# A change to a kernel

A Trainium2 kernel in raw Bass. Each change is traced through the code before it is run; then its result is given, and at the end why.

## The inputs

The reference program's inputs, by name, type and shape:

~~~text
x: float32 [16, 512, 256]
adj: float32 [16, 512, 512]
L0_gnn_W1: float32 [256, 256]
L0_gnn_b1: float32 [256]
L0_gnn_W2: float32 [256, 256]
L0_gnn_b2: float32 [256]
L0_gnn_W3: float32 [256, 256]
L0_gnn_b3: float32 [256]
L1_gnn_Wq: float32 [256, 256]
L1_gnn_bq: float32 [256]
L1_gnn_Wk: float32 [256, 256]
L1_gnn_bk: float32 [256]
L1_gnn_Wv: float32 [256, 256]
L1_gnn_bv: float32 [256]
L1_gnn_Wo: float32 [256, 256]
L1_gnn_bo: float32 [256]
~~~

## The kernel

This version passes the check below. Parts that the changes do not touch are left out, as marked.

~~~python
from contextlib import ExitStack
import numpy as np
import concourse.bass as bass
from concourse import mybir
F32 = mybir.dt.float32
F32R = mybir.dt.float32r
ALU = mybir.AluOpType
ACT = mybir.ActivationFunctionType
P = 128
HEADS = 8
EPS = 1e-5
ADJ_T, AX, H1, S2, H2, S3, OUT3, X_T, K0, Q0, V, K1, Q1 = 0, 4, 6, 8, 10, 12, 14, 18, 20, 21, 22, 24, 25
JOBS = 26
JOB_BANKS = 3
BANK = [(j + (j >= X_T)) % JOB_BANKS for j in range(JOBS)]
PARTS = [2 if j in (AX, AX + 1, H2, H2 + 1) else 1 for j in range(JOBS)]
PLAN = {
    0: [(0, 0), (1, 0)], 1: [(2, 0), (3, 0)],
    2: [(AX, 0)], 3: [(AX, 1)], 5: [(AX + 1, 0)], 6: [(AX + 1, 1)],
    7: [(H1, 0)], 8: [(H1 + 1, 0)],
    10: [(S2, 0)], 11: [(S2 + 1, 0)],
    12: [(H2, 0)], 14: [(H2, 1)], 15: [(H2 + 1, 0)], 16: [(H2 + 1, 1)],
    18: [(S3, 0)], 19: [(S3 + 1, 0)],
    20: [(OUT3, 0)], 21: [(OUT3 + 1, 0)], 22: [(OUT3 + 2, 0)], 23: [(OUT3 + 3, 0)],
    25: [(X_T, 0), (X_T + 1, 0)],
    26: [(K0, 0)], 27: [(Q0, 0)], 28: [(V, 0)], 29: [(V + 1, 0)], 30: [(K1, 0)], 31: [(Q1, 0)],
}
assert [x for i in sorted(PLAN) for x in PLAN[i]] == [(j, k) for j in range(JOBS) for k in range(PARTS[j])]
RELU_JOBS = (H1, H1 + 1, H2, H2 + 1)
VECTOR_ONLY = (*range(OUT3, X_T), V, V + 1)
SCALAR_JOBS = [j for j in range(JOBS) if j not in VECTOR_ONLY]
EXP_LAG, TRANSPOSE_LAG = 1, 4
RINV_LAG, PV_LAG, CTX_LAG, WO_LAG, Y2_LAG, STATS2_LAG, NORM2_LAG = 6, 9, 9, 10, 11, 11, 12
NORM1_LAG = 1
SPLIT_X_SLOTS, LO_OF_X_SLOTS = (9, 13), (11, 14, 17, 18)
RESIDUAL_SLOTS, X_WITH_BIAS_SLOTS = (6, 10, 12, 15), (25, 26, 27, 29)
DRAIN_SLOTS = NORM2_LAG - 3
def gcn_attention_kernel(nc, x, adj, W1, b1, W2, b2, W3, b3, Wq, bq, Wk, bk, Wv, bv, Wo, bo, out):
    B, N, F = x.shape
    NT, FC = N // P, F // P
    DH = F // HEADS
    GROUP = P // DH
    GROUPS = HEADS // GROUP
    SLOTS = HEADS * NT
    STEPS = SLOTS // GROUP
    TERMS = P // DH
    assert (NT, FC, DH, GROUP, GROUPS, TERMS) == (4, 2, 32, 4, 2, 4)
    SCORE_SCALE = 2.0 * DH ** -0.5
    STACK_DMAS = 2 * TERMS
    MASKED = 4
    ACT_COPIES = 3
# ... lines 52 to 54 left out
    with ExitStack() as ctx:
        def sb(name, shape, dt=F32):
            return ctx.enter_context(nc.sbuf_tensor(name, shape, dt))
        def sem(name):
            return ctx.enter_context(nc.semaphore(name))
        ident = sb("ident", [P, P])
# ... lines 61 to 83 left out
        w_gcn = [sb(f"w_gcn_{k}", [P, 3, FC, F], F32R) for k in "hl"]
        w_qkv = [sb(f"w_qkv_{k}", [P, 3, FC, F], F32R) for k in "hl"]
        w_o = sb("w_o", [P, FC, F])
        b_cols = sb("b_cols", [P, 4, FC])
        b_rows = sb("b_rows", [P, 3, F])
# ... lines 89 to 101 left out
        minus_half = sb("minus_half", [P, 2])
        staged = probsT[:, :, :, :].rearrange("p a h n -> p (a h n)")[:, 0:7 * FC * F]\
            .rearrange("p (w c f) -> p w c f", w=7, c=FC)
        b_staged = masked[0:2 * FC, :, 0:P]
        b_by_feature = masked[0:2 * FC, 0, P:2 * P]
        def ps(name):
            return ctx.enter_context(nc.psum_tensor(name, [P, N], F32))
        score_ps = [ps("score0"), ps("score1")]
        turn_ps = [ps("turn0"), ps("turn1")]
        ctx_ps = ps("ctx_ps")
        ctx_acc, rinv_ps, wo_ps = ctx_ps[:, 0:P], ctx_ps[:, P:2 * P], ctx_ps[:, 2 * P:2 * P + F]
        job_ps = [ps(f"job{k}") for k in range(JOB_BANKS)]
        w_loaded = sem("w_loaded")
        ident_zero, ident_ready = sem("ident_zero"), sem("ident_ready")
        b_ordered = sem("b_ordered")
        w_turned, w_hi, w_ready = sem("w_turned"), sem("w_hi"), sem("w_ready")
        x_loaded, adj_loaded = sem("x_loaded"), sem("adj_loaded")
        mask_loaded = [sem(f"mask_loaded{t}") for t in range(NT)]
        stack_ready = [sem(f"stack_ready{g}") for g in range(GROUPS)]
        v_ready = [sem(f"v_ready{g}") for g in range(GROUPS)]
        out_stored = [sem(f"out_stored{k}") for k in range(2)]
        x_hi, x_lo, xb_ready, res_ready = sem("x_hi"), sem("x_lo"), sem("xb_ready"), sem("res_ready")
        job_made, job_hi, job_done = sem("job_made"), sem("job_hi"), sem("job_done")
        hid_hi = sem("hid_hi")
        stats1_ready, mv1_ready = sem("stats1_ready"), sem("mv1_ready")
        ve1_ready, rstd1_ready, xn_ready = sem("ve1_ready"), sem("rstd1_ready"), sem("xn_ready")
        scores_made, masked_ready, shift_ready = sem("scores_made"), sem("masked_ready"), sem("shift_ready")
        probs_ready, turned = sem("probs_ready"), sem("turned")
        copied_act, copied_dve = sem("copied_act"), sem("copied_dve")
        rinv_raw, rinv_ready, pv_made, rinvT_ready, ctx_ready = (
            sem("rinv_raw"), sem("rinv_ready"), sem("pv_made"), sem("rinvT_ready"), sem("ctx_ready"))
        wo_made, y2_ready, stats2_ready, mv2_ready = (
            sem("wo_made"), sem("y2_ready"), sem("stats2_ready"), sem("mv2_ready"))
        ve2_ready, rstd2_ready, out_ready = sem("ve2_ready"), sem("rstd2_ready"), sem("out_ready")
        def exists(graph):
            b, off = graph
            return not isinstance(b, int) or 0 <= b + off < B
        def due(graph, per_graph, count):
            b, off = graph
            n = b * per_graph + (off * per_graph + count)
            return None if isinstance(n, int) and n <= 0 else n
        def held(eng, value):
            return eng.to_reg(value) if value is not None and not isinstance(value, int) else value
        def ago(b, slot, lag):
            return ((b, 0), slot - lag) if slot >= lag else ((b, -1), slot - lag + SLOTS)
        def iterations(eng, iteration, last_looped):
            iteration(-1)
            iteration(0)
            with eng.Fori(1, last_looped + 1) as b:
                iteration(b)
            for b in range(last_looped + 1, B):
                iteration(b)
            iteration(B)
        def slots(b):
            return range(DRAIN_SLOTS if isinstance(b, int) and b == B else SLOTS)
        def jobs_in(slot):
            return [j for j, part in PLAN.get(slot, []) if part == PARTS[j] - 1]
        def last_in_bank(j):
            return max(k if k < j else k - JOBS for k in range(JOBS) if k != j and BANK[k] == BANK[j])
        def scalar_count(j):
            return sum(k <= j for k in SCALAR_JOBS)
        def act_copies(slot):
            return ACT_COPIES * (slot // GROUP) + min(slot % GROUP, ACT_COPIES)
        def split_target(j):
            if j < AX:
                return [t[:, j, :] for t in adjT]
            if j < H1:
                return [t[:, (j - AX) * N:(j - AX + 1) * N] for t in prod]
            if S2 <= j < H2:
                return [t[:, (j - S2) * N:(j - S2 + 1) * N] for t in prod]
            if S3 <= j < OUT3:
                return [t[:, (j - S3) * N:(j - S3 + 1) * N] for t in prod]
            if X_T <= j < K0:
                return [t[:, j - X_T, :] for t in hids]
            raise ValueError(j)
        block = ctx.enter_context(nc.Block())
        @block.sync
        def _(sp):
            for n, w in enumerate((W1, W2, W3, Wq, Wk, Wv, Wo)):
                sp.dma_start(staged[:, n, :, :], w.rearrange("(c p) f -> p c f", p=P)).then_inc(w_loaded, 16)
            sp.dma_start(x_in[:], x_v[0]).then_inc(x_loaded, 16)
            sp.dma_start(adj_in[:], adj_v[0]).then_inc(adj_loaded, 16)
            for n, v in enumerate((b1, b2, bq, bk)):
                sp.dma_start(b_staged[FC * (n % 2):FC * (n % 2 + 1), n // 2, :], v.rearrange("(c p) -> c p", p=P)).then_inc(w_loaded, 16)
            for n, v in enumerate((b3, bv, bo)):
                sp.dma_start(b_rows[:, n, :], v.partition_broadcast(P)).then_inc(w_loaded, 16)
            def load_adj(b):
                if exists((b, 2)):
                    n = held(sp, due((b, 1), JOBS, ADJ_T + NT))
                    sp.wait_ge(ident_ready, 1)
                    sp.wait_ge(job_made, n)
                    sp.dma_start(adj_in[:], adj_v[b + 2]).then_inc(adj_loaded, 16)
            def load_x(b):
                if exists((b, 3)):
                    for used in (x_lo, xb_ready):
                        n = held(sp, due((b, 2), NT, NT))
                        sp.wait_ge(ident_ready, 1)
                        sp.wait_ge(used, n)
                    sp.dma_start(x_in[:], x_v[b + 3]).then_inc(x_loaded, 16)
            def load_mask(b, t):
                if exists((b, 1)):
                    if (n := held(sp, due((b, 0), SLOTS, SLOTS - (NT - 1 - t) * GROUP))) is not None:
                        sp.wait_ge(ident_ready, 1)
                        sp.wait_ge(masked_ready, n)
                    sp.dma_start(mask[:, t, :], adj_v[b + 1, :, t, :]).then_inc(mask_loaded[t], 16)
            def stack_group(b, g, t):
                if exists((b, 1)):
                    n = held(sp, due((b, 1), JOBS, {"k": (K0, K1), "q": (Q0, Q1)}[t][g] + 1))
                    sp.wait_ge(ident_ready, 1)
                    sp.wait_ge(job_done, n)
                    if (n := held(sp, due((b, 0), SLOTS, SLOTS // GROUPS * (g + 1)))) is not None:
                        sp.wait_ge(ident_ready, 1)
                        sp.wait_ge(scores_made, n)
                    for term in range(TERMS):
# ... lines 216 to 219 left out
            def copy_v(b, g):
                if exists((b, 1)):
                    n = held(sp, due((b, 1), JOBS, V + 2))
                    sp.wait_ge(ident_ready, 1)
                    sp.wait_ge(job_done, n)
                    if (n := held(sp, due((b, 0), STEPS, NT * (g + 1)))) is not None:
                        sp.wait_ge(ident_ready, 1)
                        sp.wait_ge(pv_made, n)
                    cols = slice(g * P, (g + 1) * P)
                    sp.dma_start(v_use[:, :, cols], v_new[:, :, cols]).then_inc(v_ready[g], 16)
            def store(graph, t):
                if exists(graph):
                    b, off = graph
                    n = held(sp, due(graph, NT, t + 1))
                    sp.wait_ge(ident_ready, 1)
                    sp.wait_ge(out_ready, n)
                    sp.dma_start(out_v[b + off, :, t, :], out_sb[:, t % 2, :]).then_inc(out_stored[t % 2], 16)
            def iteration(b):
                load_mask_of_previous = not isinstance(b, int) or b >= 0
                if load_mask_of_previous:
                    stack_group(b - 1, 1, "k")
                    store((b, -1), 1)
                    stack_group(b - 1, 1, "q")
                    load_mask(b - 1, NT - 1)
                    store((b, -1), 2)
                load_adj(b)
                if load_mask_of_previous:
                    copy_v(b - 1, 1)
                    store((b, -1), 3)
                if isinstance(b, int) and b == B:
                    return
                load_mask(b, 0)
                load_mask(b, 1)
                stack_group(b, 0, "k")
                stack_group(b, 0, "q")
                load_mask(b, 2)
                store((b, 0), 0)
                copy_v(b, 0)
                load_x(b)
            load_x(-2)
            iterations(sp, iteration, B - 4)
            for k in range(2):
                n = held(sp, due((B - 1, 0), 16 * NT // 2, 16 * NT // 2))
                sp.wait_ge(ident_ready, 1)
                sp.wait_ge(out_stored[k], n)
        @block.tensor
        def _(pe):
            def three(dst, lhs, rhs, chunks, part=0, parts=1, sources=None):
                for c in range(chunks // parts * part, chunks // parts * (part + 1)):
                    if sources is not None:
                        graph, of_chunk = sources
                        pe.wait_ge(job_done, due(graph, JOBS, of_chunk[c] + 1))
                    for i, j in ((0, 0), (0, 1), (1, 0)):
                        last = pe.matmul(dst, lhs(i, c), rhs(j, c), start=(c == 0 and i + j == 0),
                                         stop=(c == chunks - 1 and i == 1))
                return last
            axT_part = [t[:].rearrange("p (c n) -> p c n", c=FC) for t in prod]
            sup_part = [t[:].rearrange("p (t f) -> p t f", t=NT) for t in prod]
            pe.wait_ge(w_loaded, 16 * 14)
            pe.wait_ge(ident_ready, 1)
            for n, bank in enumerate((*job_ps, score_ps[0])):
                for e in range(FC):
                    for c in range(FC):
                        last = pe.transpose(bank[:, (FC * e + c) * P:(FC * e + c + 1) * P],
                                            staged[:, 3 + n, c, e * P:(e + 1) * P], ident[:])
                last.then_inc(w_turned, 1)
            pe.transpose(score_ps[1][:, 0:2 * FC], b_staged[:, 0, :], ident[0:2 * FC, 0:2 * FC])
            pe.wait_ge(b_ordered, 1)
            pe.transpose(score_ps[1][:, 2 * FC:4 * FC], b_by_feature,
                         ident[0:2 * FC, 0:2 * FC]).then_inc(w_turned, 1)
            def job(b, j, part):
                graph = (b, 1)
                if not exists(graph):
                    return
                bank = job_ps[BANK[j]]
                if part == 0 and (n := due(graph, JOBS, last_in_bank(j) + 1)) is not None:
                    pe.wait_ge(job_done, n)
                if j == ADJ_T:
                    pe.wait_ge(adj_loaded, due(graph, 16, 16))
                by_chunk = {AX: (0, 1, 2, 3), H1: (AX, AX + 1), S2: (H1, H1 + 1), H2: (S2, S2, S2 + 1, S2 + 1),
                            S3: (H2, H2 + 1), OUT3: (S3, S3, S3 + 1, S3 + 1), K0: (X_T, X_T + 1)}.get(j)
                sources = None if by_chunk is None else (graph, by_chunk)
                if j < AX:
                    for t in range(NT):
                        last = pe.transpose(bank[:, t * P:(t + 1) * P],
                                            adj_in[:, t, j * P:(j + 1) * P], ident[:])
                elif j < H1:
                    if j == AX and part == 0:
                        pe.wait_ge(x_hi, due(graph, 2, 2))
                        pe.wait_ge(x_lo, due(graph, NT, NT))
                    f = j - AX
                    last = three(bank[:], lambda i, m: xs[i][:, m, f * P:(f + 1) * P],
                                 lambda i, m: adjT[i][:, m, :], NT, part, PARTS[j], sources)
                elif j < S2:
                    f = j - H1
                    last = three(bank[:], lambda i, c: w_gcn[i][:, 0, c, f * P:(f + 1) * P],
                                 lambda i, c: axT_part[i][:, c, :], FC, sources=sources)
                elif j < H2 or S3 <= j < OUT3:
# ... lines 318 to 349 left out
                if part == PARTS[j] - 1:
                    last.then_inc(job_made, 1)
            def scores(b, i):
                graph = (b, 0)
                if not exists(graph):
                    return
                step, h = divmod(i, GROUP)
                g, t = divmod(step, NT)
                if i % (SLOTS // GROUPS) == 0:
                    pe.wait_ge(stack_ready[g], due(graph, 16 * STACK_DMAS, 16 * STACK_DMAS))
                if (n := due(graph, SLOTS, i - 1)) is not None:
                    pe.wait_ge(masked_ready, n)
                head = GROUP * g + h
                pe.matmul(score_ps[i % 2][:], stack["q"][:, head, t * P:(t + 1) * P],
                          stack["k"][:, head, :], start=True, stop=True).then_inc(scores_made, 1)
            def turn(b, i):
                graph, k = ago(b, i, TRANSPOSE_LAG)
                if not exists(graph):
                    return
                pe.wait_ge(probs_ready, due(graph, SLOTS, k + 1))
                if (k - 2) % GROUP < ACT_COPIES:
                    if (n := due(graph, ACT_COPIES * STEPS, act_copies(k - 1))) is not None:
                        pe.wait_ge(copied_act, n)
                else:
                    if (n := due(graph, STEPS, (k - 1) // GROUP)) is not None:
                        pe.wait_ge(copied_dve, n)
                for c in range(NT):
                    last = pe.transpose(turn_ps[k % 2][:, c * P:(c + 1) * P],
                                        probs[:, k % 4, c * P:(c + 1) * P], ident[:])
                last.then_inc(turned, 1)
            def context(b, i):
                if (i - PV_LAG) % GROUP:
                    return
                graph, k = ago(b, i, PV_LAG)
                if not exists(graph):
                    return
                step = k // GROUP
                g, t = divmod(step, NT)
                pe.wait_ge(copied_act, due(graph, ACT_COPIES * STEPS, ACT_COPIES * (step + 1)))
                pe.wait_ge(copied_dve, due(graph, STEPS, step + 1))
                if t == 0:
                    pe.wait_ge(v_ready[g], due(graph, 16, 16))
                if (n := due(graph, STEPS, step)) is not None:
                    pe.wait_ge(ctx_ready, n)
                if (n := due(graph, NT, max(step - NT, 0))) is not None:
                    pe.wait_ge(y2_ready, n)
                for c in range(NT):
                    for h in range(GROUP):
                        col = g * P + DH * h
                        pe.matmul(ctx_acc[DH * h:DH * (h + 1), :], v_use[:, c, col:col + DH],
                                  probsT[:, step % 2, h, c * P:(c + 1) * P],
                                  start=(c == 0), stop=(c == NT - 1), tile_position=(0, DH * h))
                pe.wait_ge(rinv_ready, due(graph, STEPS, step + 1))
                pe.transpose(rinv_ps, rinv_wide[:], ident[:]).then_inc(pv_made, 1)
            def out_product(b, i):
                if (i - WO_LAG) % GROUP:
                    return
                graph, k = ago(b, i, WO_LAG)
                step = k // GROUP
                g, t = divmod(step, NT)
                if not exists(graph) or g != GROUPS - 1:
                    return
                pe.wait_ge(ctx_ready, due(graph, STEPS, step + 1))
                for e in range(FC):
                    last = pe.matmul(wo_ps, ctxT[:, e, t, :], w_o[:, e, :], start=(e == 0), stop=(e == FC - 1))
                last.then_inc(wo_made, 1)
            def iteration(b):
                for i in slots(b):
                    scores(b, i)
                    turn(b, i)
                    context(b, i)
                    out_first = K0 in jobs_in(i)
                    if out_first:
                        out_product(b, i)
                    for j, part in PLAN.get(i, []):
                        job(b, j, part)
                    if not out_first:
                        out_product(b, i)
            pe.wait_ge(w_ready, 9)
            iterations(pe, iteration, B - 2)
        @block.scalar
        def _(act):
            def copy_turned(b, i):
                graph, k = ago(b, i, TRANSPOSE_LAG)
                step, h = divmod(k, GROUP)
                if not exists(graph) or h >= ACT_COPIES:
                    return
                act.wait_ge(turned, due(graph, SLOTS, k + 1))
                if (n := due(graph, STEPS, step - 1)) is not None:
                    act.wait_ge(pv_made, n)
                act.activation(probsT[:, step % 2, h, :], turn_ps[k % 2][:], ACT.Copy).then_inc(copied_act, 1)
            def exponentials(b, i):
                graph, k = ago(b, i, EXP_LAG)
                if not exists(graph):
                    return
                step, h = divmod(k, GROUP)
                act.wait_ge(shift_ready, due(graph, SLOTS, k + 1))
                if (n := due(graph, SLOTS, k - 3)) is not None:
                    act.wait_ge(turned, n)
                if h == 0 and (n := due(graph, STEPS, step - 1)) is not None:
                    act.wait_ge(rinv_raw, n)
                act.activation(probs[:, k % 4, :], masked[:, k % MASKED, :], ACT.Exp, bias=shift[:, h:h + 1],
                               scale=SCORE_SCALE, accum_out=rowsum[:, step % 2, h:h + 1]).then_inc(probs_ready, 1)
            def job(b, j):
                graph = (b, 1)
                if not exists(graph) or j in VECTOR_ONLY:
                    return
                bank = job_ps[BANK[j]][:]
                act.wait_ge(job_made, due(graph, JOBS, j + 1))
                if j in RELU_JOBS:
                    layer, f = (0, j - H1) if j < S2 else (1, j - H2)
                    if (n := due(graph, JOBS, S2 if layer else H2 + 2 - JOBS)) is not None:
                        act.wait_ge(job_done, n)
                    act.activation(hid[:, f, :], bank, ACT.Relu, bias=b_cols[:, layer, f:f + 1]).then_inc(job_hi, 1)
                elif j in (K0, Q0, K1, Q1):
                    g = 0 if j < V else 1
                    t = "q" if j in (Q0, Q1) else "k"
                    if (n := due(graph, 16 * STACK_DMAS, 0)) is not None:
                        act.wait_ge(stack_ready[g], n)
                    act.activation(qk[t][0][:, g, :], bank, ACT.Identity,
                                   bias=b_cols[:, 2 + (t == "k"), g:g + 1]).then_inc(job_hi, 1)
                else:
                    act.activation(split_target(j)[0], bank, ACT.Copy).then_inc(job_hi, 1)
            def split_x(b, k):
                graph = (b, 2)
                if exists(graph):
                    act.wait_ge(x_loaded, due(graph, 16, 16))
                    if (n := due((b, 1), JOBS, AX + 2)) is not None:
                        act.wait_ge(job_made, n)
                    half = slice(2 * k, 2 * k + 2)
                    act.activation(xs[0][:, half, :], x_in[:, half, :], ACT.Copy).then_inc(x_hi, 1)
            def iteration(b):
                for i in slots(b):
                    copy_turned(b, i)
                    exponentials(b, i)
                    if i in SPLIT_X_SLOTS:
                        split_x(b, SPLIT_X_SLOTS.index(i))
                    for j in jobs_in(i):
                        job(b, j)
            for k in range(2):
                split_x(-2, k)
            act.wait_ge(w_ready, 9)
            iterations(act, iteration, B - 3)
        @block.vector
        def _(dve):
            dve.wait_ge(w_loaded, 16 * 14)
            dve.tensor_copy(b_by_feature.rearrange("n (d h) -> n d h", h=GROUP),
                            b_staged[:, 1, :].rearrange("n (h d) -> n d h", h=GROUP)).then_inc(b_ordered, 1)
            dve.tensor_copy(w_gcn[0][:], staged[:, 0:3, :, :]).then_inc(w_hi, 1)
            dve.wait_ge(w_hi, 1)
            dve.tensor_tensor(w_gcn[1][:], staged[:, 0:3, :, :], w_gcn[0][:].bitcast(F32),
                              ALU.subtract).then_inc(w_ready, 1)
            for n, bank in enumerate((*job_ps, score_ps[0])):
                turned_w = bank[:].rearrange("p (e f) -> p e f", e=FC)
                dve.wait_ge(w_turned, n + 1)
                for e in range(FC if n < 3 else 0):
                    split = "(g h d) -> g d h" if n < 2 else "(g h d) -> g h d"
                    hi, lo = (w_qkv[i][:, n, e, :].rearrange("p (g a b) -> p g a b", g=GROUPS,
                                                             a=DH if n < 2 else GROUP) for i in range(2))
                    src = turned_w[:, e, :].rearrange(f"p {split}".replace("-> ", "-> p "), g=GROUPS, h=GROUP)
                    dve.tensor_copy(hi, src).then_inc(w_hi, 1)
                    dve.wait_ge(w_hi, FC * n + e + 2)
                    dve.tensor_tensor(lo, src, hi.bitcast(F32), ALU.subtract).then_inc(w_ready, 1)
                if n == 3:
                    dve.tensor_copy(w_o[:], turned_w).then_inc(w_ready, 1)
            dve.wait_ge(w_turned, 5)
            dve.tensor_copy(b_cols[:].rearrange("p n c -> p (n c)"), score_ps[1][:, 0:4 * FC]).then_inc(w_ready, 1)
            def mask_scores(b, i):
                graph = (b, 0)
                if not exists(graph):
                    return
                t = i // GROUP % NT
                made = held(dve, due(graph, SLOTS, i + 1))
                used = held(dve, due(graph, SLOTS, i + 1 - MASKED))
                loaded = held(dve, due(graph, 16, 16))
                dve.wait_ge(ident_ready, 1)
                dve.wait_ge(scores_made, made)
                if used is not None:
                    dve.wait_ge(probs_ready, used)
                if i % GROUP == 0 and i < SLOTS // GROUPS:
                    dve.wait_ge(mask_loaded[t], loaded)
                dve.tensor_tensor_reduce(masked[:, i % MASKED, :], score_ps[i % 2][:], mask[:, t, :], 1.0,
                                         float(np.finfo(np.float32).min), ALU.mult, ALU.max,
                                         rowmax[:, i % GROUP:i % GROUP + 1]).then_inc(masked_ready, 1)
            def copy_turned(b, i):
                graph, k = ago(b, i, TRANSPOSE_LAG)
                step, h = divmod(k, GROUP)
                if not exists(graph) or h < ACT_COPIES:
                    return
                dve.wait_ge(turned, due(graph, SLOTS, k + 1))
                if (n := due(graph, STEPS, step - 1)) is not None:
                    dve.wait_ge(pv_made, n)
                dve.tensor_copy(probsT[:, step % 2, h, :], turn_ps[k % 2][:]).then_inc(copied_dve, 1)
            def reciprocals(b, i):
                if (i - RINV_LAG) % GROUP:
                    return
                graph, k = ago(b, i, RINV_LAG)
                if not exists(graph):
                    return
                step = k // GROUP
                dve.wait_ge(probs_ready, due(graph, SLOTS, GROUP * (step + 1)))
                dve.reciprocal(rinv[:, step % 2, :], rowsum[:, step % 2, :]).then_inc(rinv_raw, 1)
# ... lines 552 to 564 left out
            def copy_reciprocals(b, i):
                if (i - CTX_LAG) % GROUP:
                    return
                graph, k = ago(b, i, CTX_LAG)
                if not exists(graph):
                    return
                step = k // GROUP
                g, t = divmod(step, NT)
                dve.wait_ge(pv_made, due(graph, STEPS, step + 1))
                dve.tensor_copy(rinvT[:], rinv_ps).then_inc(rinvT_ready, 1)
            def normalise_context(b, i):
                if (i - CTX_LAG) % GROUP:
                    return
                graph, k = ago(b, i, CTX_LAG)
                if not exists(graph):
                    return
                step = k // GROUP
                g, t = divmod(step, NT)
                dve.wait_ge(rinvT_ready, due(graph, STEPS, step + 1))
                dve.tensor_tensor(ctxT[:, g, t, :], ctx_acc, rinvT[:], ALU.mult).then_inc(ctx_ready, 1)
            def residual2(b, i):
                if (i - Y2_LAG) % GROUP:
                    return
                graph, k = ago(b, i, Y2_LAG)
                g, t = divmod(k // GROUP, NT)
                if not exists(graph) or g != GROUPS - 1:
                    return
                dve.wait_ge(wo_made, due(graph, NT, t + 1))
                dve.wait_ge(res_ready, due(graph, NT, NT))
                dve.tensor_tensor(y2[:, t % 2, :], wo_ps, res[:, t, :], ALU.add).then_inc(y2_ready, 1)
            def moments2(b, i):
                if (i - STATS2_LAG) % GROUP:
                    return
                graph, k = ago(b, i, STATS2_LAG)
                g, t = divmod(k // GROUP, NT)
                if not exists(graph) or g != GROUPS - 1:
                    return
                dve.wait_ge(y2_ready, due(graph, NT, t + 1))
                dve.bn_stats(stats2[:, t % 2, :], y2[:, t % 2, :]).then_inc(stats2_ready, 1)
            def variance2(b, i):
                if (i - STATS2_LAG) % GROUP:
                    return
                graph, k = ago(b, i, STATS2_LAG)
                g, t = divmod(k // GROUP, NT)
                if not exists(graph) or g != GROUPS - 1:
                    return
                n = held(dve, due(graph, NT, t + 1))
                dve.wait_ge(ident_ready, 1)
                dve.wait_ge(stats2_ready, n)
                dve.bn_aggr(mv2[:, t % 2, :], stats2[:, t % 2, :]).then_inc(mv2_ready, 1)
            def normalise2(b, i):
                if (i - NORM2_LAG) % GROUP:
                    return
                graph, k = ago(b, i, NORM2_LAG)
                g, t = divmod(k // GROUP, NT)
                if not exists(graph) or g != GROUPS - 1:
                    return
                dve.wait_ge(rstd2_ready, due(graph, NT, t + 1))
                if (n := due(graph, 16 * NT // 2, 16 * (t // 2))) is not None:
                    dve.wait_ge(out_stored[t % 2], n)
                dve.tensor_scalar(out_sb[:, t % 2, :], y2[:, t % 2, :], mv2[:, t % 2, 0:1], rstd2[:, t % 2, 0:1],
                                  ALU.subtract, ALU.mult).then_inc(out_ready, 1)
            def job(b, j):
                graph = (b, 1)
                if not exists(graph):
                    return
                bank = job_ps[BANK[j]][:]
                if j in VECTOR_ONLY:
                    dve.wait_ge(job_made, due(graph, JOBS, j + 1))
                else:
                    dve.wait_ge(job_hi, due(graph, len(SCALAR_JOBS), scalar_count(j)))
                if j in RELU_JOBS:
                    f = j - (H1 if j < S2 else H2)
                    order = (H1, H1 + 1, H2, H2 + 1).index(j)
                    dve.tensor_copy(hids[0][:, f, :], hid[:, f, :]).then_inc(hid_hi, 1)
                    dve.wait_ge(hid_hi, due(graph, len(RELU_JOBS), order + 1))
                    dve.tensor_tensor(hids[1][:, f, :], hid[:, f, :], hids[0][:, f, :].bitcast(F32),
                                      ALU.subtract).then_inc(job_done, 1)
                elif j in (K0, Q0, K1, Q1):
                    g = 0 if j < V else 1
                    t = "q" if j in (Q0, Q1) else "k"
                    dve.scalar_tensor_tensor(out=qk[t][1][:, g, :], in0=bank,
                                             scalar=b_cols[:, 2 + (t == "k"), g:g + 1],
                                             in1=qk[t][0][:, g, :].bitcast(F32),
                                             op0=ALU.add, op1=ALU.subtract).then_inc(job_done, 1)
                elif j in (V, V + 1):
                    for g in range(GROUPS):
                        if (n := due(graph, 16, 0)) is not None:
                            dve.wait_ge(v_ready[g], n)
                    n = 2 * (j - V)
                    dve.tensor_tensor(v_new[:, n:n + 2, :], bank.rearrange("p (t f) -> p t f", t=2),
                                      b_rows[:, 1:2, :].to_broadcast([P, 2, F]), ALU.add).then_inc(job_done, 1)
                else:
                    hi, lo = split_target(j)
                    dve.tensor_tensor(lo, bank, hi.bitcast(F32), ALU.subtract).then_inc(job_done, 1)
            def residual1(b, t):
                graph = (b, 1)
                if not exists(graph):
                    return
                a, k = divmod(t, 2)
                dve.wait_ge(job_made, due(graph, JOBS, OUT3 + t + 1))
                dve.wait_ge(xb_ready, due(graph, NT, t + 1))
                dve.tensor_tensor(y1[:, a, k, :], job_ps[BANK[OUT3 + t]][:, 0:F], xb[:, t, :],
                                  ALU.add).then_inc(job_done, 1)
            def moments1(b, t):
                graph = (b, 1)
                if not exists(graph):
                    return
                a, k = divmod(t, 2)
                dve.wait_ge(job_done, due(graph, JOBS, OUT3 + t + 1))
                dve.bn_stats(stats1[:, a, k, :], y1[:, a, k, :]).then_inc(stats1_ready, 1)
            def variance1(b, t):
                graph = (b, 1)
                if not exists(graph):
                    return
                a, k = divmod(t, 2)
                n = held(dve, due(graph, NT, t + 1))
                dve.wait_ge(ident_ready, 1)
                dve.wait_ge(stats1_ready, n)
                dve.bn_aggr(mv1[:, a, k, :], stats1[:, a, k, :]).then_inc(mv1_ready, 1)
            def normalise1(b, a):
                graph = (b, 1)
                if not exists(graph):
                    return
                dve.wait_ge(rstd1_ready, due(graph, 2, a + 1))
                if (n := due(graph, NT, 0)) is not None:
                    dve.wait_ge(res_ready, n)
                for t in range(2):
                    dve.tensor_scalar(xn[:, 2 * a + t, :], y1[:, a, t, :], mv1[:, a, t, 0:1],
                                      rstd1[:, a, t:t + 1], ALU.subtract, ALU.mult).then_inc(xn_ready, 1)
            def iteration(b):
                for i in slots(b):
                    outs = [j - OUT3 for j in jobs_in(i) if OUT3 <= j < X_T]
                    mask_scores(b, i)
                    if OUT3 + 3 in jobs_in(i - NORM1_LAG):
                        for a in range(2):
                            normalise1(b, a)
                    reciprocals(b, i)
                    copy_reciprocals(b, i)
                    copy_turned(b, i)
                    for t in outs:
                        residual1(b, t)
                    widen_reciprocals(b, i)
                    normalise_context(b, i)
                    for t in outs:
                        moments1(b, t)
                    residual2(b, i)
                    for j in jobs_in(i):
                        if not OUT3 <= j < X_T:
                            job(b, j)
                    moments2(b, i)
                    for t in outs:
                        variance1(b, t)
                    normalise2(b, i)
                    variance2(b, i)
            iterations(dve, iteration, B - 2)
        @block.gpsimd
        def _(pool):
            pool.memset(ident[:], 0.0).then_inc(ident_zero, 1)
            pool.memset(minus_half[:], -0.5).then_inc(ident_zero, 1)
            pool.wait_ge(ident_zero, 2)
            pool.affine_select(out=ident[:], in_=ident[:], compare_op=ALU.not_equal, fill=1.0, base=0,
                               pattern=[[-1, P]], channel_multiplier=1).then_inc(ident_ready, 1)
            def shifts(b, i):
                graph = (b, 0)
                if exists(graph):
                    h = i % GROUP
                    n = held(pool, due(graph, SLOTS, i + 1))
                    pool.wait_ge(ident_ready, 1)
                    pool.wait_ge(masked_ready, n)
                    pool.tensor_scalar(shift[:, h:h + 1], rowmax[:, h:h + 1], -SCORE_SCALE, None,
                                       ALU.mult).then_inc(shift_ready, 1)
            def lo_of_x(b, t):
                graph = (b, 2)
                if exists(graph):
                    pool.wait_ge(x_hi, due(graph, 2, t // 2 + 1))
                    pool.tensor_tensor(xs[1][:, t, :], x_in[:, t, :], xs[0][:, t, :].bitcast(F32),
                                       ALU.subtract).then_inc(x_lo, 1)
            def x_with_bias(b, t):
                graph = (b, 2)
                if exists(graph):
                    if (n := due((b, 1), JOBS, X_T)) is not None:
                        pool.wait_ge(job_done, n)
                    pool.tensor_tensor(xb[:, t, :], x_in[:, t, :], b_rows[:, 0, :], ALU.add).then_inc(xb_ready, 1)
            def residual(b, t):
                graph = (b, 0)
                if exists(graph):
                    pool.wait_ge(xn_ready, due(graph, NT, NT))
                    if (n := due(graph, NT, 0)) is not None:
                        pool.wait_ge(y2_ready, n)
                    pool.tensor_tensor(res[:, t, :], xn[:, t, :], b_rows[:, 2, :], ALU.add).then_inc(res_ready, 1)
            def rstd_1(b, a):
                graph = (b, 1)
                if exists(graph):
                    n = held(pool, due(graph, NT, 2 * a + 2))
                    pool.wait_ge(ident_ready, 1)
                    pool.wait_ge(mv1_ready, n)
                    pool.tensor_scalar(ve1[:, a, :], mv1[:, a, :, 1], EPS, None, ALU.add).then_inc(ve1_ready, 1)
                    pool.wait_ge(ve1_ready, due(graph, 2, a + 1))
                    pool.tensor_tensor(rstd1[:, a, :], ve1[:, a, :], minus_half[:], ALU.pow).then_inc(rstd1_ready, 1)
            def rstd_2(b, i):
                if (i - STATS2_LAG) % GROUP:
# ... lines 767 to 771 left out
                n = held(pool, due(graph, NT, t + 1))
                pool.wait_ge(ident_ready, 1)
                pool.wait_ge(mv2_ready, n)
                pool.tensor_scalar(ve2[:, t % 2, :], mv2[:, t % 2, 1:2], EPS, None, ALU.add).then_inc(ve2_ready, 1)
                pool.wait_ge(ve2_ready, due(graph, NT, t + 1))
                pool.tensor_tensor(rstd2[:, t % 2, :], ve2[:, t % 2, :], minus_half[:, 0:1],
                                   ALU.pow).then_inc(rstd2_ready, 1)
            def iteration(b):
                for i in slots(b):
                    shifts(b, i)
                    rstd_2(b, i)
                    if i in LO_OF_X_SLOTS:
                        lo_of_x(b, LO_OF_X_SLOTS.index(i))
                    if i in X_WITH_BIAS_SLOTS:
                        x_with_bias(b, X_WITH_BIAS_SLOTS.index(i))
                    if i in RESIDUAL_SLOTS:
                        residual(b, RESIDUAL_SLOTS.index(i))
                    for a in range(2):
                        if OUT3 + 2 * a + 1 in jobs_in(i):
                            rstd_1(b, a)
            pool.wait_ge(w_loaded, 16 * 14)
            for t in range(NT):
                lo_of_x(-2, t)
            for t in range(NT):
                x_with_bias(-2, t)
            iterations(pool, iteration, B - 3)
_INS = ["x", "adj", "L0_gnn_W1", "L0_gnn_b1", "L0_gnn_W2", "L0_gnn_b2", "L0_gnn_W3", "L0_gnn_b3",
        "L1_gnn_Wq", "L1_gnn_bq", "L1_gnn_Wk", "L1_gnn_bk", "L1_gnn_Wv", "L1_gnn_bv", "L1_gnn_Wo", "L1_gnn_bo"]
def kernel(**inputs):
    import concourse.bacc as _bacc
    from concourse.bass_utils import run_bass_kernel_spmd as _run
    nc = _bacc.Bacc("TRN2", target_bir_lowering=False, num_devices=1)
    arrays, args = {}, []
    for name in _INS:
        a = np.ascontiguousarray(inputs[name])
        arrays[f"in_{name}"] = a
        args.append(nc.dram_tensor(f"in_{name}", a.shape, mybir.dt.from_np(a.dtype), kind="ExternalInput").ap())
    out = nc.dram_tensor("out", inputs["x"].shape, F32, kind="ExternalOutput").ap()
# ... lines 810 to 813 left out
~~~

## The check

Each version is built for the chip and then run in the instruction-level simulator with its race detector on. The run must end, and the outputs must be finite and agree with the reference within bounds. A version can fail by a data race, a semaphore race, a deadlock, NaN or inf, wrong values, a read of memory that it has not written, or a refusal by the build. The simulator fills memory that was never written with NaN and refuses most reads of bytes that still belong to an earlier tile.

## Change 1, to the kernel above

~~~diff
--- before.py
+++ after.py
@@ -34,6 +34,8 @@
 NORM1_LAG = 1
 SPLIT_X_SLOTS, LO_OF_X_SLOTS = (9, 13), (11, 14, 17, 18)
 RESIDUAL_SLOTS, X_WITH_BIAS_SLOTS = (6, 10, 12, 15), (25, 26, 27, 29)
+QKVO = ((1, 7, 12), (0, 10, 15), (2, 25, 26), (3, 25, 27))
+GCN_SLOT, BIAS_SLOT = 1, 3
 DRAIN_SLOTS = NORM2_LAG - 3
 def gcn_attention_kernel(nc, x, adj, W1, b1, W2, b2, W3, b3, Wq, bq, Wk, bk, Wv, bv, Wo, bo, out):
     B, N, F = x.shape
@@ -111,9 +113,11 @@
         ctx_ps = ps("ctx_ps")
         ctx_acc, rinv_ps, wo_ps = ctx_ps[:, 0:P], ctx_ps[:, P:2 * P], ctx_ps[:, 2 * P:2 * P + F]
         job_ps = [ps(f"job{k}") for k in range(JOB_BANKS)]
-        w_loaded = sem("w_loaded")
+        w_ps, b_ps = (score_ps[0], turn_ps[0], turn_ps[1], ctx_ps), score_ps[1]
+        gcn_loaded, b_loaded, w_loaded = sem("gcn_loaded"), sem("b_loaded"), sem("w_loaded")
         ident_zero, ident_ready = sem("ident_zero"), sem("ident_ready")
-        b_ordered = sem("b_ordered")
+        gcn_hi, gcn_ready = sem("gcn_hi"), sem("gcn_ready")
+        b_ordered, b_turned, b_ready = sem("b_ordered"), sem("b_turned"), sem("b_ready")
         w_turned, w_hi, w_ready = sem("w_turned"), sem("w_hi"), sem("w_ready")
         x_loaded, adj_loaded = sem("x_loaded"), sem("adj_loaded")
         mask_loaded = [sem(f"mask_loaded{t}") for t in range(NT)]
@@ -152,6 +156,8 @@
             for b in range(last_looped + 1, B):
                 iteration(b)
             iteration(B)
+        def starting(b):
+            return isinstance(b, int) and b == -1
         def slots(b):
             return range(DRAIN_SLOTS if isinstance(b, int) and b == B else SLOTS)
         def jobs_in(slot):
@@ -177,14 +183,16 @@
         block = ctx.enter_context(nc.Block())
         @block.sync
         def _(sp):
-            for n, w in enumerate((W1, W2, W3, Wq, Wk, Wv, Wo)):
-                sp.dma_start(staged[:, n, :, :], w.rearrange("(c p) f -> p c f", p=P)).then_inc(w_loaded, 16)
             sp.dma_start(x_in[:], x_v[0]).then_inc(x_loaded, 16)
             sp.dma_start(adj_in[:], adj_v[0]).then_inc(adj_loaded, 16)
+            for n, w in enumerate((W1, W2, W3)):
+                sp.dma_start(staged[:, n, :, :], w.rearrange("(c p) f -> p c f", p=P)).then_inc(gcn_loaded, 16)
             for n, v in enumerate((b1, b2, bq, bk)):
-                sp.dma_start(b_staged[FC * (n % 2):FC * (n % 2 + 1), n // 2, :], v.rearrange("(c p) -> c p", p=P)).then_inc(w_loaded, 16)
+                sp.dma_start(b_staged[FC * (n % 2):FC * (n % 2 + 1), n // 2, :], v.rearrange("(c p) -> c p", p=P)).then_inc(b_loaded, 16)
             for n, v in enumerate((b3, bv, bo)):
-                sp.dma_start(b_rows[:, n, :], v.partition_broadcast(P)).then_inc(w_loaded, 16)
+                sp.dma_start(b_rows[:, n, :], v.partition_broadcast(P)).then_inc(b_loaded, 16)
+            for n, w in enumerate((Wq, Wk, Wv, Wo)):
+                sp.dma_start(staged[:, 3 + n, :, :], w.rearrange("(c p) f -> p c f", p=P)).then_inc(w_loaded, 16)
             def load_adj(b):
                 if exists((b, 2)):
                     n = held(sp, due((b, 1), JOBS, ADJ_T + NT))
@@ -275,18 +283,19 @@
                 return last
             axT_part = [t[:].rearrange("p (c n) -> p c n", c=FC) for t in prod]
             sup_part = [t[:].rearrange("p (t f) -> p t f", t=NT) for t in prod]
-            pe.wait_ge(w_loaded, 16 * 14)
-            pe.wait_ge(ident_ready, 1)
-            for n, bank in enumerate((*job_ps, score_ps[0])):
+            def turn_weights(n, w):
+                pe.wait_ge(w_loaded, 16 * 4)
                 for e in range(FC):
                     for c in range(FC):
-                        last = pe.transpose(bank[:, (FC * e + c) * P:(FC * e + c + 1) * P],
-                                            staged[:, 3 + n, c, e * P:(e + 1) * P], ident[:])
+                        last = pe.transpose(w_ps[n][:, (FC * e + c) * P:(FC * e + c + 1) * P],
+                                            staged[:, 3 + w, c, e * P:(e + 1) * P], ident[:])
                 last.then_inc(w_turned, 1)
-            pe.transpose(score_ps[1][:, 0:2 * FC], b_staged[:, 0, :], ident[0:2 * FC, 0:2 * FC])
-            pe.wait_ge(b_ordered, 1)
-            pe.transpose(score_ps[1][:, 2 * FC:4 * FC], b_by_feature,
-                         ident[0:2 * FC, 0:2 * FC]).then_inc(w_turned, 1)
+            def turn_biases():
+                pe.wait_ge(b_loaded, 16 * 7)
+                pe.transpose(b_ps[:, 0:2 * FC], b_staged[:, 0, :], ident[0:2 * FC, 0:2 * FC])
+                pe.wait_ge(b_ordered, 1)
+                pe.transpose(b_ps[:, 2 * FC:4 * FC], b_by_feature,
+                             ident[0:2 * FC, 0:2 * FC]).then_inc(b_turned, 1)
             def job(b, j, part):
                 graph = (b, 1)
                 if not exists(graph):
@@ -296,6 +305,13 @@
                     pe.wait_ge(job_done, n)
                 if j == ADJ_T:
                     pe.wait_ge(adj_loaded, due(graph, 16, 16))
+                if starting(b):
+                    for layer, first in enumerate((H1, S2, S3)):
+                        if j == first:
+                            pe.wait_ge(gcn_ready, layer + 1)
+                    for n, first in enumerate((K0, Q0, V)):
+                        if j == first:
+                            pe.wait_ge(w_ready, FC * (n + 1))
                 by_chunk = {AX: (0, 1, 2, 3), H1: (AX, AX + 1), S2: (H1, H1 + 1), H2: (S2, S2, S2 + 1, S2 + 1),
                             S3: (H2, H2 + 1), OUT3: (S3, S3, S3 + 1, S3 + 1), K0: (X_T, X_T + 1)}.get(j)
                 sources = None if by_chunk is None else (graph, by_chunk)
@@ -410,11 +426,17 @@
                 if not exists(graph) or g != GROUPS - 1:
                     return
                 pe.wait_ge(ctx_ready, due(graph, STEPS, step + 1))
+                if isinstance(b, int) and b == 0:
+                    pe.wait_ge(w_ready, 3 * FC + 1)
                 for e in range(FC):
                     last = pe.matmul(wo_ps, ctxT[:, e, t, :], w_o[:, e, :], start=(e == 0), stop=(e == FC - 1))
                 last.then_inc(wo_made, 1)
             def iteration(b):
                 for i in slots(b):
+                    if starting(b):
+                        for n, (w, turn_slot, _) in enumerate(QKVO):
+                            if i == turn_slot:
+                                turn_weights(n, w)
                     scores(b, i)
                     turn(b, i)
                     context(b, i)
@@ -425,7 +447,9 @@
                         job(b, j, part)
                     if not out_first:
                         out_product(b, i)
-            pe.wait_ge(w_ready, 9)
+                    if starting(b) and i == BIAS_SLOT:
+                        turn_biases()
+            pe.wait_ge(ident_ready, 1)
             iterations(pe, iteration, B - 2)
         @block.scalar
         def _(act):
@@ -456,6 +480,8 @@
                     return
                 bank = job_ps[BANK[j]][:]
                 act.wait_ge(job_made, due(graph, JOBS, j + 1))
+                if starting(b) and j == H1:
+                    act.wait_ge(b_ready, 1)
                 if j in RELU_JOBS:
                     layer, f = (0, j - H1) if j < S2 else (1, j - H2)
                     if (n := due(graph, JOBS, S2 if layer else H2 + 2 - JOBS)) is not None:
@@ -486,34 +512,37 @@
                         split_x(b, SPLIT_X_SLOTS.index(i))
                     for j in jobs_in(i):
                         job(b, j)
+                    if starting(b) and i == GCN_SLOT:
+                        act.wait_ge(gcn_loaded, 16 * 3)
+                        for layer in range(3):
+                            act.activation(w_gcn[0][:, layer, :, :], staged[:, layer, :, :],
+                                           ACT.Copy).then_inc(gcn_hi, 1)
             for k in range(2):
                 split_x(-2, k)
-            act.wait_ge(w_ready, 9)
             iterations(act, iteration, B - 3)
         @block.vector
         def _(dve):
-            dve.wait_ge(w_loaded, 16 * 14)
-            dve.tensor_copy(b_by_feature.rearrange("n (d h) -> n d h", h=GROUP),
-                            b_staged[:, 1, :].rearrange("n (h d) -> n d h", h=GROUP)).then_inc(b_ordered, 1)
-            dve.tensor_copy(w_gcn[0][:], staged[:, 0:3, :, :]).then_inc(w_hi, 1)
-            dve.wait_ge(w_hi, 1)
-            dve.tensor_tensor(w_gcn[1][:], staged[:, 0:3, :, :], w_gcn[0][:].bitcast(F32),
-                              ALU.subtract).then_inc(w_ready, 1)
-            for n, bank in enumerate((*job_ps, score_ps[0])):
-                turned_w = bank[:].rearrange("p (e f) -> p e f", e=FC)
+            def split_weights(n, w):
+                turned_w = w_ps[n][:].rearrange("p (e f) -> p e f", e=FC)
                 dve.wait_ge(w_turned, n + 1)
-                for e in range(FC if n < 3 else 0):
-                    split = "(g h d) -> g d h" if n < 2 else "(g h d) -> g h d"
-                    hi, lo = (w_qkv[i][:, n, e, :].rearrange("p (g a b) -> p g a b", g=GROUPS,
-                                                             a=DH if n < 2 else GROUP) for i in range(2))
-                    src = turned_w[:, e, :].rearrange(f"p {split}".replace("-> ", "-> p "), g=GROUPS, h=GROUP)
+                if w == 3:
+                    dve.tensor_copy(w_o[:], turned_w).then_inc(w_ready, 1)
+                    return
+                for e in range(FC):
+                    order = "p (g h d) -> p g d h" if w < 2 else "p (g h d) -> p g h d"
+                    hi, lo = (w_qkv[i][:, w, e, :].rearrange("p (g a b) -> p g a b", g=GROUPS,
+                                                             a=DH if w < 2 else GROUP) for i in range(2))
+                    src = turned_w[:, e, :].rearrange(order, g=GROUPS, h=GROUP)
                     dve.tensor_copy(hi, src).then_inc(w_hi, 1)
-                    dve.wait_ge(w_hi, FC * n + e + 2)
+                    dve.wait_ge(w_hi, FC * n + e + 1)
                     dve.tensor_tensor(lo, src, hi.bitcast(F32), ALU.subtract).then_inc(w_ready, 1)
-                if n == 3:
-                    dve.tensor_copy(w_o[:], turned_w).then_inc(w_ready, 1)
-            dve.wait_ge(w_turned, 5)
-            dve.tensor_copy(b_cols[:].rearrange("p n c -> p (n c)"), score_ps[1][:, 0:4 * FC]).then_inc(w_ready, 1)
+            def order_biases():
+                dve.wait_ge(b_loaded, 16 * 7)
+                dve.tensor_copy(b_by_feature.rearrange("n (d h) -> n d h", h=GROUP),
+                                b_staged[:, 1, :].rearrange("n (h d) -> n d h", h=GROUP)).then_inc(b_ordered, 1)
+            def keep_biases():
+                dve.wait_ge(b_turned, 1)
+                dve.tensor_copy(b_cols[:].rearrange("p n c -> p (n c)"), b_ps[:, 0:4 * FC]).then_inc(b_ready, 1)
             def mask_scores(b, i):
                 graph = (b, 0)
                 if not exists(graph):
@@ -717,6 +746,14 @@
                         variance1(b, t)
                     normalise2(b, i)
                     variance2(b, i)
+                    if starting(b):
+                        for n, (w, _, split_slot) in enumerate(QKVO):
+                            if i == split_slot:
+                                split_weights(n, w)
+                        if i == BIAS_SLOT - 1:
+                            order_biases()
+                        if i == BIAS_SLOT:
+                            keep_biases()
             iterations(dve, iteration, B - 2)
         @block.gpsimd
         def _(pool):
@@ -789,9 +826,13 @@
                     for a in range(2):
                         if OUT3 + 2 * a + 1 in jobs_in(i):
                             rstd_1(b, a)
-            pool.wait_ge(w_loaded, 16 * 14)
             for t in range(NT):
                 lo_of_x(-2, t)
+            for layer in range(3):
+                pool.wait_ge(gcn_hi, layer + 1)
+                pool.tensor_tensor(w_gcn[1][:, layer, :, :], staged[:, layer, :, :],
+                                   w_gcn[0][:, layer, :, :].bitcast(F32), ALU.subtract).then_inc(gcn_ready, 1)
+            pool.wait_ge(b_loaded, 16 * 7)
             for t in range(NT):
                 x_with_bias(-2, t)
             iterations(pool, iteration, B - 3)
~~~

### Trace

1. The diff, in order.
   - Constants: `QKVO` rows (weight, turn slot, split slot), `GCN_SLOT` 1, `BIAS_SLOT` 3.
   - Names: `w_ps` = score0, turn0, turn1, ctx_ps; `b_ps` = score1; new semaphores `gcn_loaded`, `b_loaded`, `gcn_hi`, `gcn_ready`, `b_turned`, `b_ready`; helper `starting(b)`.
   - Sync: x and adj go first, then three GCN weights, seven biases, four other weights, on three semaphores.
   - Tensor: weight and bias transposes move into iteration -1; job and `out_product` gain waits; the opening `w_ready` 9 wait goes.
   - Scalar: three copies to `w_gcn[0]` at slot 1; a `b_ready` wait before H1; the opening wait goes.
   - Vector: weight splits at slots 12, 15, 26, 27; bias work at slots 2 and 3; the opening block goes.
   - Pool: computes `w_gcn[1]`; its `w_loaded` wait becomes `b_loaded`, placed later.

2. DMA totals. `gcn_loaded` gets 3 × 16 = 48 and is awaited at `16 * 3`. `b_loaded` gets (4 + 3) × 16 = 112, awaited at `16 * 7`. `w_loaded` gets 4 × 16 = 64, awaited at `16 * 4`. Each wait is for the full total, so mixed partial completions cannot satisfy it early; the Trainium skill's DMA page makes the full count the landing signal.

3. Can the start deadlock? Sync issues all sixteen initial loads without a wait. Scalar runs `split_x(-2, k)`, then slot 0 and slot 1 jobs, adjacency 0 to 3. Job 3 reuses bank 0, so the tensor engine waits `job_done` 1, which Vector supplies from job 0 after `job_hi` 1. Vector has nothing before that. Scalar then waits for 48 and copies. Pool does four `lo_of_x` (needing `x_hi`, already issued), three `gcn_hi` waits, then `b_loaded`, then `x_with_bias`. No engine in that chain waits for Pool beyond `x_lo`, which precedes the new waits. Sync's `load_x(-2)` waits for `xb_ready` 4, now later, but nothing on that chain needs a later Sync DMA.

4. Bias order. Vector at the end of slot 2 runs `order_biases`; its only earlier jobs are adjacency 0 to 3, since AX has two parts and completes at slot 3. The tensor engine at the end of slot 3 transposes, waits `b_ordered` 1, transposes again, increments `b_turned`. Vector's slot 3 runs the AX job, whose `job_hi` comes from Scalar after its slot 1 copies, then `keep_biases`. The AX matmuls were issued before the bias turn, so there is no cycle.

5. GCN weights. Does the tensor engine read `w_gcn` too early? H1, S2 and S3 wait for `gcn_ready` 1, 2, 3. Pool increments after writing the low part, and it waited `gcn_hi` of the same layer, so the high part is covered too. H1 uses layer 0 in the printed code; the S2 and S3 weight reads are left out, though their names give layers 1 and 2. On operands: `ACT.Copy` into F32R and Pool `subtract` into F32R use the forms of `split_x` and `lo_of_x`, all in SBUF, so Pool's lack of PSUM access is not touched.

6. Index order of Q, K, V. Trip n=0 turns w=1 (Wk, `staged[:, 4]`) at slot 7 into score0; n=1 turns w=0 at slot 10 into turn0; n=2 and n=3 turn Wv and Wo at slot 25. Splits store to `w_qkv[i][:, w]`. `w_hi` waits are 1, 2, 3, 4, 5, 6, matching the removal of the one GCN increment. `w_ready` reaches 2 after Wk, 4 after Wq, 6 after Wv, 7 after Wo. K0 waits 2, Q0 4, V 6: the right weights in `(K0, Q0, V)` order. `out_product` waits `3 * FC + 1` = 7. Its first real trip is step 4, k=16, i=26 in iteration 0, with b an int, so the wait is emitted.

7. Slot cycles late in iteration -1. Vector's slot 26 first does job K0, then splits Wv. K0 needs tensor slot 26, which needs `w_ready` 2 from slot 12. V at tensor slot 28 needs 6 from Vector slot 26. Wo at slot 27 follows job Q0, which needs 4. Every awaited producer sits in an earlier slot.

8. `b_cols` readers. Scalar waits `b_ready` before H1, and in-order covers later bias uses. Vector reads `b_cols` itself in K0's `scalar_tensor_tensor`, a same-engine read after write: the Trainium skill's VectorE page says the DRAIN after every DVE op does not make this safe. Is there a semaphore path? Vector waits `job_hi` for K0; that increment comes from Scalar after its `b_ready` wait. The path exists.

9. `b_rows` readers. Pool's `x_with_bias` follows its `b_loaded` wait; Vector's V job follows the same wait at slot 2; Pool's `residual` comes later. All are covered.

10. `staged` lies in `probsT` (7 × 2 × 256 = 3584 floats). The first overwrite is Scalar's `copy_turned` at iteration 0, slot 4, after `turned` 1. That increment follows the tensor engine's transposes of `staged`, and its `gcn_ready` 3 wait at S3, hence Pool's and Scalar's reads. Vector's probsT copy waits `turned` as well. Likewise `masked`, holding the staged biases, is first written after `scores_made` 1, behind the bias transposes.

11. PSUM reuse. score0, turn0, turn1 are read by Vector before `w_ready` 2, 4, 6, which the tensor engine awaits before V, so before scores. score1 is read before `b_ready`, which Scalar awaits before H1; the tensor engine awaits H1's `job_done`. During iteration -1 no main-loop stage has an existing graph on these banks.

12. ctx_ps is the delicate one: the Wo copy at Vector slot 27 reads the whole bank, yet `w_ready` 7 is awaited only at iteration 0, slot 26, while `context` writes at slot 9. Is the write ordered? `context` waits `copied_dve` 1, incremented by Vector's `copy_turned` at slot 7 of iteration 0. The skill calls Vector's queue strict FIFO, and a semaphore chain also runs: that copy depends on `turned`, back through `probs_ready`, `shift_ready` and `masked_ready`, all after the Wo copy in Vector's queue. The bank is free by then.

13. Unseen lines: parts of the job body, `stack_group`, `rstd_2` and `widen_reciprocals`; the diff does not change them.

14. Weighing. No fault was met. The riskiest access is the Wo copy from ctx_ps, closed by `pe.wait_ge(copied_dve, due(graph, STEPS, step + 1))`. A pass is expected; the residue is a stricter race model on that bank.

Verdict before the run: it passes the check (chance of passing: 88 in 100).

### Result

The version passed the check.

## Why change 1 passed

A near version deadlocked:

~~~text
DeadlockException: Deadlock detected!
simulate(): machine quiescent with 58 timeline(s) still parked — deadlock:
  core 0 I-2988: parked on SemWait { wait: SyncWait { sync_type: semaphore, id: 129, ant_name: Some("job_made"), wait_mode: sem_ge_imm, wait_value: Some(5), wait_reg: None }, receive_overhead_ns: 8 }
  core 0 I-4036: parked on SemWait { wait: SyncWait { sync_type: semaphore, id: 130, ant_name: Some("job_hi"), wait_mode: sem_ge_imm, wait_value: Some(5), wait_reg: None }, receive_overhead_ns: 7 }
[cut]
~~~

From that version to this one:

~~~diff
--- before.py
+++ after.py
@@ -438,6 +438,4 @@
                             if i == turn_slot:
                                 turn_weights(n, w)
-                        if i == BIAS_SLOT:
-                            turn_biases()
                     scores(b, i)
                     turn(b, i)
@@ -450,4 +448,6 @@
                     if not out_first:
                         out_product(b, i)
+                    if starting(b) and i == BIAS_SLOT:
+                        turn_biases()
             pe.wait_ge(ident_ready, 1)
             iterations(pe, iteration, B - 2)
@@ -541,4 +541,5 @@
                 dve.tensor_copy(b_by_feature.rearrange("n (d h) -> n d h", h=GROUP),
                                 b_staged[:, 1, :].rearrange("n (h d) -> n d h", h=GROUP)).then_inc(b_ordered, 1)
+            def keep_biases():
                 dve.wait_ge(b_turned, 1)
                 dve.tensor_copy(b_cols[:].rearrange("p n c -> p (n c)"), b_ps[:, 0:4 * FC]).then_inc(b_ready, 1)
@@ -750,6 +751,8 @@
                             if i == split_slot:
                                 split_weights(n, w)
+                        if i == BIAS_SLOT - 1:
+                            order_biases()
                         if i == BIAS_SLOT:
-                            order_biases()
+                            keep_biases()
             iterations(dve, iteration, B - 2)
         @block.gpsimd
~~~

The easiest place to break was the bias transpose at slot 3. The tensor engine waits `pe.wait_ge(b_ordered, 1)`, which Vector supplies, while Vector's slot 3 work waits for the AX job that the tensor engine completes in that slot: `PLAN` has `3: [(AX, 1)]`.

In the near version `turn_biases()` stood ahead of the slot's jobs, and `order_biases()` stood at the end of Vector's slot 3. Vector was parked in job AX on `job_hi` 5. Scalar was parked on `job_made` 5, which AX's second part raises. That part stood behind the wait on `b_ordered`, whose increment stood behind Vector's wait. The message shows `job_made` 5 (I-2988) and `job_hi` 5 (I-4036); the tensor wait is in the cut part, so `b_ordered` there is likely.

The passing version cuts the ring twice. `if i == BIAS_SLOT - 1:` runs `order_biases()` after slot 2, where Vector has only jobs 0 to 3 behind it. `turn_biases()` now follows the slot's jobs, and `keep_biases()` takes the later `b_turned` wait. By the code either move alone would break this ring (not run). The rule comes from the code: each engine's stream waits in order, so an increment must not sit behind a wait that depends on it.

On a chip. No chip run of this version is shown, and a pass in the simulator leaves that open.

The trace in hindsight. The forecast was right. Step 4 decided it: order after slot 2, turn after the AX matmuls, "so there is no cycle". No step's conclusion is false, but the last sentence of step 7 holds only for the weight waits: Vector's jobs K0 and Q0 also wait for the tensor engine's and Scalar's work of the same slot. Recounted: sixteen initial loads; totals 48, 112 and 64; `w_hi` 1 to 6; `w_ready` 2, 4, 6, 7; first `out_product` at slot 26; `copied_dve` 1 from slot 7. Step 5 took the layers of S2 and S3 from their names, since those weight reads are left out. The pass settles, for the simulator, the closing doubt about a stricter race model on `ctx_ps`.

To carry over. When setup work is moved from before the loop into numbered slots on several engines, place each cross-engine increment against the waits already ahead of it in its own engine's slot, and trace whether one of those waits needs the engine that is waiting for that increment.
